# Hand-over of the first batch's key masks to the first attention chunks: semaphores and waits at the end of phase one

A Trainium2 kernel in raw Bass, reviewed for correctness before it was run.

## The reference

~~~python
import numpy as np
import jax
import jax.numpy as jnp
def _softmax(x, axis=-1):
    return jax.nn.softmax(x, axis=axis)
def _gelu(x):
    return jax.nn.gelu(x, approximate=True)
def _silu(x):
    return jax.nn.silu(x)
def _sigmoid(x):
    return jax.nn.sigmoid(x)
def _layernorm(x, axis=-1, eps=1e-05):
    m = jnp.mean(x, axis=axis, keepdims=True)
    v = jnp.var(x, axis=axis, keepdims=True)
    return (x - m) / jnp.sqrt(v + eps)
def _scatter_add(tgt, idx, src, axis=0):
    return tgt.at[idx].add(src)
def _segment_sum(src, seg, n):
    return jax.ops.segment_sum(src, seg, n)
kernel_name = 'mk_recurrent_d1_jaxref_r8_885042'
def setup_inputs(seed: int=0):
    np.random.seed(seed)
    _w = jnp.asarray
    def _L0_attn_setup():
        import jax, jax.numpy as jnp
        import numpy as np
        NUM_HEADS = 16
        NUM_UNITS = 128
        NEG = -2.0 ** 32 + 1.0
        EPS = 1e-08
        def _attention(x, Wq, bq, Wk, bk, Wv, bv, gamma, beta):
            B, T, C = x.shape
            H = NUM_HEADS
            U = NUM_UNITS
            dh = U // H
            Q = jax.nn.relu(x @ Wq + bq)
            K = jax.nn.relu(x @ Wk + bk)
            V = jax.nn.relu(x @ Wv + bv)
            Qh = Q.reshape(B, T, H, dh)
            Kh = K.reshape(B, T, H, dh)
            Vh = V.reshape(B, T, H, dh)
            scores = jnp.einsum('bqhd,bkhd->bhqk', Qh, Kh) / np.sqrt(dh)
            key_mask = jnp.sign(jnp.abs(jnp.sum(x, axis=-1)))
            scores = jnp.where(key_mask[:, None, None, :] == 0, NEG, scores)
            tril = jnp.tril(jnp.ones((T, T), dtype=scores.dtype))
            scores = jnp.where(tril[None, None, :, :] == 0, NEG, scores)
            attn = jax.nn.softmax(scores, axis=-1)
            query_mask = jnp.sign(jnp.abs(jnp.sum(x, axis=-1)))
            attn = attn * query_mask[:, None, :, None]
            out = jnp.einsum('bhqk,bkhd->bqhd', attn, Vh).reshape(B, T, U)
            out = out + x
            mean = jnp.mean(out, axis=-1, keepdims=True)
            var = jnp.mean((out - mean) ** 2, axis=-1, keepdims=True)
            normalized = (out - mean) / jnp.sqrt(var + EPS)
            return gamma * normalized + beta
        key = jax.random.key(seed)
        ks = jax.random.split(key, 8)
        B, T, C = (2, 256, 128)
        U = NUM_UNITS
        x = jax.random.normal(ks[0], (B, T, C), dtype=jnp.float32)
        s = 1.0 / np.sqrt(C)
        Wq = jax.random.normal(ks[1], (C, U), dtype=jnp.float32) * s
        Wk = jax.random.normal(ks[2], (C, U), dtype=jnp.float32) * s
        Wv = jax.random.normal(ks[3], (C, U), dtype=jnp.float32) * s
        bq = jnp.zeros((U,), dtype=jnp.float32)
        bk = jnp.zeros((U,), dtype=jnp.float32)
        bv = jnp.zeros((U,), dtype=jnp.float32)
        gamma = jnp.ones((U,), dtype=jnp.float32)
        beta = jnp.zeros((U,), dtype=jnp.float32)
        return {'x': x, 'Wq': Wq, 'bq': bq, 'Wk': Wk, 'bk': bk, 'Wv': Wv, 'bv': bv, 'gamma': gamma, 'beta': beta}
    _L0_attn_in = _L0_attn_setup()
    def _L0_ffn_setup():
        import jax, jax.numpy as jnp
        import numpy as np
        MICRO_BATCHES = 2
        TOP_K = 2
        NUM_EXPERTS = 8
        B, S, D = (4, 512, 128)
        H = 4 * D
        key = jax.random.key(seed)
        ks = jax.random.split(key, 8)
        s = 0.02
        return {'x': jax.random.normal(ks[0], (B, S, D), jnp.float32), 'ln_scale': jnp.ones((D,), jnp.float32), 'ln_bias': jnp.zeros((D,), jnp.float32), 'attn_w': jax.random.normal(ks[1], (D, D), jnp.float32) * s, 'attn_b': jnp.zeros((D,), jnp.float32), 'gate_w': jax.random.normal(ks[2], (NUM_EXPERTS, D), jnp.float32) * s, 'w1': jax.random.normal(ks[3], (NUM_EXPERTS, D, H), jnp.float32) * s, 'b1': jnp.zeros((NUM_EXPERTS, H), jnp.float32), 'w2': jax.random.normal(ks[4], (NUM_EXPERTS, H, D), jnp.float32) * s, 'b2': jnp.zeros((NUM_EXPERTS, D), jnp.float32), 'next_w': jax.random.normal(ks[5], (D, D), jnp.float32) * s, 'next_b': jnp.zeros((D,), jnp.float32)}
    _L0_ffn_in = _L0_ffn_setup()
    _d = {'L0_attn_x': _L0_attn_in['x'], 'L0_attn_Wq': _L0_attn_in['Wq'], 'L0_attn_bq': _L0_attn_in['bq'], 'L0_attn_Wk': _L0_attn_in['Wk'], 'L0_attn_bk': _L0_attn_in['bk'], 'L0_attn_Wv': _L0_attn_in['Wv'], 'L0_attn_bv': _L0_attn_in['bv'], 'L0_attn_gamma': _L0_attn_in['gamma'], 'L0_attn_beta': _L0_attn_in['beta'], 'L0_ffn_ln_scale': _L0_ffn_in['ln_scale'], 'L0_ffn_ln_bias': _L0_ffn_in['ln_bias'], 'L0_ffn_attn_w': _L0_ffn_in['attn_w'], 'L0_ffn_attn_b': _L0_ffn_in['attn_b'], 'L0_ffn_gate_w': _L0_ffn_in['gate_w'], 'L0_ffn_w1': _L0_ffn_in['w1'], 'L0_ffn_b1': _L0_ffn_in['b1'], 'L0_ffn_w2': _L0_ffn_in['w2'], 'L0_ffn_b2': _L0_ffn_in['b2'], 'L0_ffn_next_w': _L0_ffn_in['next_w'], 'L0_ffn_next_b': _L0_ffn_in['next_b']}
    _x0 = _d['L0_attn_x']
    _d['L0_attn_x'] = jax.random.normal(jax.random.fold_in(jax.random.key(seed), 1), (8, 512, 128), dtype=_x0.dtype)
    del _x0
    return _d
def reference(L0_attn_x, L0_attn_Wq, L0_attn_bq, L0_attn_Wk, L0_attn_bk, L0_attn_Wv, L0_attn_bv, L0_attn_gamma, L0_attn_beta, L0_ffn_ln_scale, L0_ffn_ln_bias, L0_ffn_attn_w, L0_ffn_attn_b, L0_ffn_gate_w, L0_ffn_w1, L0_ffn_b1, L0_ffn_w2, L0_ffn_b2, L0_ffn_next_w, L0_ffn_next_b):
    def _L0_attn_ref(x, Wq, bq, Wk, bk, Wv, bv, gamma, beta):
        import jax, jax.numpy as jnp
        import numpy as np
        NUM_HEADS = 16
        NUM_UNITS = 128
        NEG = -2.0 ** 32 + 1.0
        EPS = 1e-08
        def _attention(x, Wq, bq, Wk, bk, Wv, bv, gamma, beta):
            B, T, C = x.shape
            H = NUM_HEADS
            U = NUM_UNITS
            dh = U // H
            Q = jax.nn.relu(x @ Wq + bq)
            K = jax.nn.relu(x @ Wk + bk)
            V = jax.nn.relu(x @ Wv + bv)
            Qh = Q.reshape(B, T, H, dh)
            Kh = K.reshape(B, T, H, dh)
            Vh = V.reshape(B, T, H, dh)
            scores = jnp.einsum('bqhd,bkhd->bhqk', Qh, Kh) / np.sqrt(dh)
            key_mask = jnp.sign(jnp.abs(jnp.sum(x, axis=-1)))
            scores = jnp.where(key_mask[:, None, None, :] == 0, NEG, scores)
            tril = jnp.tril(jnp.ones((T, T), dtype=scores.dtype))
            scores = jnp.where(tril[None, None, :, :] == 0, NEG, scores)
            attn = jax.nn.softmax(scores, axis=-1)
            query_mask = jnp.sign(jnp.abs(jnp.sum(x, axis=-1)))
            attn = attn * query_mask[:, None, :, None]
            out = jnp.einsum('bhqk,bkhd->bqhd', attn, Vh).reshape(B, T, U)
            out = out + x
            mean = jnp.mean(out, axis=-1, keepdims=True)
            var = jnp.mean((out - mean) ** 2, axis=-1, keepdims=True)
            normalized = (out - mean) / jnp.sqrt(var + EPS)
            return gamma * normalized + beta
        return _attention(x, Wq, bq, Wk, bk, Wv, bv, gamma, beta)
    def _L0_ffn_ref(x, ln_scale, ln_bias, attn_w, attn_b, gate_w, w1, b1, w2, b2, next_w, next_b):
        import jax, jax.numpy as jnp
        import numpy as np
        MICRO_BATCHES = 2
        TOP_K = 2
        NUM_EXPERTS = 8
        B, S, D = (4, 512, 128)
        H = 4 * D
        b, s, d = x.shape
        flat = x.reshape(b * s, d)
        mu = jnp.mean(flat, axis=-1, keepdims=True)
        var = jnp.mean((flat - mu) ** 2, axis=-1, keepdims=True)
        xn = (flat - mu) * jax.lax.rsqrt(var + 1e-05) * ln_scale + ln_bias
        x_attn = xn @ attn_w.T + attn_b + flat
        logits = x_attn @ gate_w.T
        _vals, _idx = jax.lax.top_k(logits, TOP_K)
        e = w1.shape[0]
        n = b * s // (MICRO_BATCHES * e)
        xe = x_attn.reshape(MICRO_BATCHES, e, n, d)
        h = jax.nn.gelu(jnp.einsum('mend,edh->menh', xe, w1) + b1[None, :, None, :], approximate=False)
        eo = jnp.einsum('menh,ehd->mend', h, w2) + b2[None, :, None, :]
        eo = eo.reshape(b * s, d)
        out = jax.nn.gelu(eo @ next_w.T + next_b, approximate=False)
        return out.reshape(b, s, d)
    x = L0_attn_x
    xn = _layernorm(x, axis=-1)
    s = _L0_attn_ref(xn, L0_attn_Wq, L0_attn_bq, L0_attn_Wk, L0_attn_bk, L0_attn_Wv, L0_attn_bv, L0_attn_gamma, L0_attn_beta)
    g = _silu(_L0_ffn_ref(xn, L0_ffn_ln_scale, L0_ffn_ln_bias, L0_ffn_attn_w, L0_ffn_attn_b, L0_ffn_gate_w, L0_ffn_w1, L0_ffn_b1, L0_ffn_w2, L0_ffn_b2, L0_ffn_next_w, L0_ffn_next_b))
    x = x + s * g
    return x
_drawn_inputs = setup_inputs
def setup_inputs(seed=0):
    import zlib
    import numpy as np
    out = dict(_drawn_inputs(seed))
    spreads = {'L0_attn_bq': (0.0, 0.8),
     'L0_attn_bk': (0.0, 0.8),
     'L0_attn_bv': (0.0, 0.8),
     'L0_attn_gamma': (1.0, 0.6),
     'L0_attn_beta': (0.0, 0.8),
     'L0_ffn_ln_scale': (1.0, 0.6),
     'L0_ffn_ln_bias': (0.0, 0.8),
     'L0_ffn_attn_b': (0.0, 0.8),
     'L0_ffn_b1': (0.0, 0.8),
     'L0_ffn_b2': (0.0, 0.8),
     'L0_ffn_next_b': (0.0, 0.8)}
    factors = {'L0_attn_Wq': 8.0,
     'L0_attn_Wk': 8.0,
     'L0_attn_Wv': 8.0,
     'L0_ffn_attn_w': 8.0,
     'L0_ffn_w1': 8.0,
     'L0_ffn_w2': 8.0,
     'L0_ffn_next_w': 7.827}
    for name, (base, spread) in spreads.items():
        noise = np.random.default_rng([zlib.crc32(name.encode()), seed]).standard_normal(out[name].shape)
        drawn = base * np.exp(spread * noise) if base else spread * noise
        out[name] = jnp.asarray(drawn.astype(out[name].dtype))
    for name, factor in factors.items():
        out[name] = (out[name] * factor).astype(out[name].dtype)
    return out
~~~

## The kernel before

This version passed the check below.

Parts that the change does not touch are left out, as marked.

~~~python
from contextlib import ExitStack
import concourse.bass as bass
from concourse import mybir
F32 = mybir.dt.float32
BF16 = mybir.dt.bfloat16
I32 = mybir.dt.int32
ALU = mybir.AluOpType
ACT = mybir.ActivationFunctionType
AX = mybir.AxisListType
P = 128
B, T, C = 8, 512, 128
HEADS, DH = 16, 8
E, HID = 8, 512
MB = 2
NT = B * T // P
TB = T // P
STEPS = B // MB
MT = NT // MB
LOADS = ((0, 2 * TB), (2 * TB, 2 * TB), (4 * TB, NT - 4 * TB))
GROUPS = ((0, 4 * TB), (4 * TB, 2 * TB), (6 * TB, 2 * TB))
FIRST = {t0 // TB: k for k, (t0, n) in enumerate(GROUPS)}
EC = T // 2
HC = HID // P
G = 4
NG = HEADS // G
PARTS = 3
VW = DH + 1
SPLIT = PARTS * PARTS * DH
MROW = SPLIT
LIVE = MROW + 1 + PARTS
BLOCK = 3
BAR_ROWS = 48
STACK = LIVE + BAR_ROWS
assert BAR_ROWS * BLOCK >= P and STACK <= P
QROWS = PARTS * DH + 1 + PARTS
BAR_KEYS = (0.0, 2.0 ** -37, 2.0 ** 13, 2.0 ** 63)
BAR_QUERIES = (-2.0 ** 62, -2.0 ** 12, -2.0 ** -38)
STORES = (PARTS + 1, 2 * PARTS - 1)
BIG = 2.0 ** 100
HELD = 22
LATE_ROWS = {2: 6}
IDLE_PRODUCTS = 8
SCALE = float(DH) ** -0.5
RSQRT_SEED = 0x5F3759DF
TOP12 = -4096
class Tokens:
    def __init__(self, eng):
        self.eng, self.counts = eng, {}
    def next(self, sem, n=1):
        key = id(sem)
        count = self.counts.get(key, (sem, 0))[1] + n
        self.counts[key] = (sem, count)
        return count
    def settle(self):
        for sem, count in self.counts.values():
            self.eng.sem_inc(sem, -count)
        self.counts = {}
def rsqrt_newton(link, dve, y, t, a, steps):
    link(dve.tensor_scalar(t.bitcast(I32), a.bitcast(I32), 1, None, ALU.logical_shift_right))
    link(dve.tensor_scalar(y.bitcast(I32), t.bitcast(I32), -1, RSQRT_SEED, ALU.mult, ALU.add))
    for _ in range(steps):
        link(dve.tensor_tensor(t, y, y, ALU.mult))
        link(dve.tensor_tensor(t, t, a, ALU.mult))
        link(dve.tensor_scalar(t, t, -0.5, 1.5, ALU.mult, ALU.add))
        link(dve.tensor_tensor(y, y, t, ALU.mult))
def row_sum(link, dve, total, s16, s8, s4, s2, src):
    add = dve.tensor_tensor
    link(dve.tensor_reduce(s16, src.rearrange("p n (k l) -> p n l k", l=16), AX.X, ALU.add))
    v = s16.rearrange("p n (a b l) -> p n a b l", a=2, b=2)
    link(add(s8, v[:, :, :, 0, :], v[:, :, :, 1, :], ALU.add))
    link(add(s4, s8[:, :, 0, :], s8[:, :, 1, :], ALU.add))
    v = s4.rearrange("p n (a b) -> p n a b", b=2)
    link(add(s2, v[:, :, :, 0], v[:, :, :, 1], ALU.add))
    link(add(total, s2[:, :, 0], s2[:, :, 1], ALU.add))
def build(nc, x, wq, wk, wv, wattn, wnext, w1, w2, cols, rows, out):
    with ExitStack() as ctx:
        build_program(nc, ctx, x, wq, wk, wv, wattn, wnext, w1, w2, cols, rows, out)
def build_program(nc, ctx, x, wq, wk, wv, wattn, wnext, w1, w2, cols, rows, out):
    def sb(name, shape, dt=F32, where=ctx):
        return where.enter_context(nc.sbuf_tensor(name, shape, dt))
    def sem(name):
        return ctx.enter_context(nc.semaphore(name))
    x_tiles = x.rearrange("b (n p) c -> p (b n) c", p=P)
    out_tiles = out.rearrange("b (n p) c -> p (b n) c", p=P)
    q_dram = nc.dram_tensor("q_scratch", (B, QROWS, HEADS, T), BF16, kind="Internal").ap()
    k_dram = nc.dram_tensor("k_scratch", (B, 2 * PARTS - 1, DH, HEADS, T), BF16, kind="Internal").ap()
    mask_dram = nc.dram_tensor("mask_scratch", (NT, P), BF16, kind="Internal").ap()
    x_all = sb("x_all", [P, NT, C])
    xn_all = sb("xn_all", [P, NT, C])
    gate_all = sb("gate_all", [P, NT, C])
    v_all = sb("v_all", [P, NT, HEADS * VW])
    zero_all = sb("zero_all", [P, NT])
    live_all = sb("live_all", [P, NT])
    ones_b = sb("ones_b", [PARTS, T], BF16)
    ident = sb("ident", [P, P])
    ident_b = sb("ident_b", [P, P], BF16)
    bar_q = sb("bar_q", [BAR_ROWS, T], BF16)
    bar_k = sb("bar_k", [BAR_ROWS, T], BF16)
    q_fixed = sb("q_fixed", [HEADS, 1 + PARTS, T], BF16)
    rows_sb = sb("rows_sb", [P, 4, C])
    half = sb("half", [P, 2, C])
    mx = sb("mx", [P, 2, G, TB])
    UNIT_DMAS = 16 * (2 * PARTS + 1)
    w1_room, w2_room = sb("w1_room", [P, E * HID]), sb("w2_room", [P, E * HC * C])
    assert NG * G * T == 2 * E * HID == 2 * E * HC * C
    w1_sb = w1_room[:, :].rearrange("p (e h) -> p e h", e=E)
    w2_sb = w2_room[:, :].rearrange("p (e j d) -> p e j d", e=E, j=HC)
    def stack_of(room):
        return room[:, :].bitcast(BF16).rearrange("p (g h t) -> p g h t", g=NG, h=G)
    q_own, k_own = sb("q_own", [P, E * HID]), sb("k_own", [P, E * HID])
    qx, kx = [stack_of(q_own), stack_of(w1_room)], [stack_of(k_own), stack_of(w2_room)]
    stack_in = [[sem(f"stack_in{par}_{g}") for g in range(NG)] for par in range(2)]
    mask_in = sem("first_mask_in")
    fixed_in = [[sem(f"fixed_in{par}_{g}") for g in range(NG)] for par in range(2)]
    banks = ctx.enter_context(nc.psum_tensor("banks", [P, 8, 512], F32))
    def load_queries(sp, b, par, g):
        for r in range(PARTS):
            n = QROWS if r == PARTS - 1 else PARTS * DH
            src = q_dram[bass.ds(b, 1), 0:n, G * g:G * g + G, :].rearrange("b r h t -> (b r) (h t)")
            sp.dma_start(qx[par][PARTS * DH * r:PARTS * DH * r + n, g].rearrange("p h t -> p (h t)"),
                         src).then_inc(stack_in[par][g], 16)
    def load_keys(sp, b, par, g):
        for r in range(PARTS):
            src = k_dram[bass.ds(b, 1), r:r + PARTS, :, G * g:G * g + G, :].rearrange("b p d h t -> (b p d) (h t)")
            sp.dma_start(kx[par][PARTS * DH * r:PARTS * DH * (r + 1), g].rearrange("p h t -> p (h t)"),
                         src).then_inc(stack_in[par][g], 16)
    def load_mask(sp, b, par, g, done):
        src = mask_dram[bass.ds(b * TB, TB), :].rearrange("n t -> (n t)")
        sp.dma_start(kx[par][MROW:MROW + 1, g],
                     src.unsqueeze(0).unsqueeze(0).broadcast_to([1, G, T])).then_inc(done, 16)
    def load_fixed(sp, par, g):
        sp.dma_start(kx[par][MROW + 1:LIVE, g],
                     ones_b[:, :].unsqueeze(1).broadcast_to([PARTS, G, T])).then_inc(fixed_in[par][g], 16)
        for stack, bar in ((kx[par], bar_k), (qx[par], bar_q)):
            sp.dma_start(stack[LIVE:STACK, g],
                         bar[:, :].unsqueeze(1).broadcast_to([BAR_ROWS, G, T])).then_inc(fixed_in[par][g], 16)
    SCHUNKS = ([(3, (h,)) for h in range(G)] + [(2, (h,)) for h in range(G)]
               + [(1, (0, 1)), (1, (2, 3)), (0, tuple(range(G)))])
    NS = len(SCHUNKS)
    SLOTS, RING = 4, 3
    FIRST_CHUNKS = SLOTS
    S0, ST0, OT = 0, SLOTS, SLOTS + RING
    with ExitStack() as one:
        def s1(name, shape, dt=F32):
            return sb(name, shape, dt, one)
        wq_sb, wk_sb, wv_sb = s1("wq_sb", [P, C]), s1("wk_sb", [P, C]), s1("wv_sb", [P, C])
        wattn_sb, wnext_sb = s1("wattn_sb", [P, C]), s1("wnext_sb", [P, C])
        cols_sb = s1("cols_sb", [P, cols.shape[1]])
        bq, bk, ln_scale, ln_bias, attn_b = (cols_sb[:, k:k + 1] for k in range(5))
        b2 = [cols_sb[:, 5 + e:6 + e] for e in range(E)]
        b1 = [[cols_sb[:, 5 + E + HC * e + j:6 + E + HC * e + j] for j in range(HC)] for e in range(E)]
        ones_p = s1("ones_p", [P, P], BF16)
        bias_rest = s1("bias_rest", [P, 2, C])
        bias_part = s1("bias_part", [P, PARTS, 2, C], BF16)
        bias_rows = s1("bias_rows", [P, 2, C], BF16)
        s16, s8, s4 = s1("s16", [P, NT, 16]), s1("s8", [P, NT, 2, 4]), s1("s4", [P, NT, 4])
        s2 = s1("s2", [P, NT, 2])
        win = s1("win", [P, NT, 4])
        small = s1("small", [P, 16, NT])
        cen, work = xn_all, gate_all
        quo = s1("quo", [P, TB, C])
        qhi = s1("qhi", [P, TB, C])
        qlo = s1("qlo", [P, TB, C])
        xl_st = s1("xl_st", [P, 2, TB, C])
        shift = s1("shift", [P, NT])
        xnT = s1("xnT", [P, 2, T])
        xlT = s1("xlT", [P, T])
        xaT = s1("xaT", [P, T])
        hid = s1("hid", [P, 2, HC, EC])
        eoT = s1("eoT", [P, T])
        full = s1("full", [P, 2, T])
        rest = s1("rest", [P, 2, T])
        mask_b = s1("mask_b", [P, NT], BF16)
        maskT = s1("maskT", [NT, P], BF16)
        parts = s1("parts", [P, 2, 2, PARTS, T], BF16)
        TRX, TRL, QB, KB, VB, XB, H0B = range(7)
        x_in = [sem(f"x_in{k}") for k in range(len(LOADS))]
        rows_in, bias_ready = sem("rows_in"), sem("bias_ready")
        pool_self = sem("pool_self")
        w_in, w_ffn_in = sem("w_in"), sem("w_ffn_in")
        blank, consts = sem("blank"), sem("consts")
        bars_ready = sem("bars_ready")
        dve_self, act_self = sem("dve_self"), sem("act_self")
        xn_ready, sums_ready = sem("xn_ready"), sem("sums_ready")
        lanes_ready, seeds_ready = sem("lanes_ready"), sem("seeds_ready")
# ... lines 186 to 198 left out
        first_done = sem("first_done")
        mask_ready, maskT_done, maskT_ready, mask_out = (sem(n) for n in (
            "mask_ready", "maskT_done", "maskT_ready", "mask_out"))
        mean, var, a, v2, y, y2, t, t2, s, sh, sl, r, nr, rem, t3 = (small[:, k, :] for k in range(15))
        def store_queries(sp, i):
# ... lines 204 to 212 left out
        with nc.Block() as block:
# ... lines 214 to 240 left out
            def _(pool):
# ... lines 242 to 273 left out
                def bar_rows():
# ... lines 275 to 278 left out
                    for k in range(BLOCK - 1, -1, -1):
                        below(bar_q, k, BAR_QUERIES[k - 1] if k > 0 else 0.0)
                    below(bar_q, BLOCK - 1, 0.0, -1)
                    for bar in (bar_k, bar_q):
# ... lines 283 to 287 left out
                tt = pool.tensor_tensor
                def second_roots(group):
                    at = slice(group[0], group[0] + group[1])
                    for _ in range(3):
                        link(tt(t2[:, at], y2[:, at], y2[:, at], ALU.mult))
                        link(tt(t2[:, at], t2[:, at], v2[:, at], ALU.mult))
                        link(pool.tensor_scalar(t2[:, at], t2[:, at], -0.5, 1.5, ALU.mult, ALU.add))
                        link(tt(y2[:, at], y2[:, at], t2[:, at], ALU.mult))
                    if group == GROUPS[0]:
                        pool.wait_ge(root_done, 1)
                    link(tt(y2[:, at], y2[:, at], s[:, at], ALU.mult))
                def halves(x, hi, lo, u, w):
                    link(pool.tensor_scalar(u, x, 4097.0, None, ALU.mult))
                    link(tt(w, u, x, ALU.subtract))
                    link(tt(hi, u, w, ALU.subtract))
                    link(tt(lo, x, hi, ALU.subtract))
                def first_roots(tok, group):
                    at = slice(group[0], group[0] + group[1])
                    a_, y_, t_, u_, s_, sh_, sl_, rem_ = (v[:, at] for v in (a, y, t, t3, s, sh, sl, rem))
                    pool.wait_ge(seeds_ready, tok.next(seeds_ready))
                    for _ in range(3):
                        link(tt(t_, y_, y_, ALU.mult))
                        link(tt(t_, t_, a_, ALU.mult))
                        link(pool.tensor_scalar(t_, t_, -0.5, 1.5, ALU.mult, ALU.add))
                        link(tt(y_, y_, t_, ALU.mult))
                    link(tt(s_, a_, y_, ALU.mult))
                    halves(s_, sh_, sl_, t_, u_)
                    link(tt(t_, sh_, sh_, ALU.mult))
                    link(tt(rem_, a_, t_, ALU.subtract))
                    link(tt(t_, sh_, sl_, ALU.mult))
                    link(tt(t_, t_, t_, ALU.add))
                    link(tt(rem_, rem_, t_, ALU.subtract))
                    link(tt(t_, sl_, sl_, ALU.mult))
                    link(tt(rem_, rem_, t_, ALU.subtract))
                    link(tt(t_, rem_, y_, ALU.mult))
                    link(pool.tensor_scalar(t_, t_, 0.5, None, ALU.mult))
                    link(tt(s_, s_, t_, ALU.add))
                def root_halves(group):
                    at = slice(group[0], group[0] + group[1])
                    halves(s[:, at], sh[:, at], sl[:, at], t[:, at], t3[:, at])
                    pool.sem_inc(roots_ready, 1)
                def totals(tok, i):
                    at = slice(TB * i, TB * i + TB)
                    pool.wait_ge(lanes_ready, tok.next(lanes_ready))
                    v = s16[:, at, :].rearrange("p n (a b l) -> p n a b l", a=2, b=2)
                    link(tt(s8[:, at, :, :], v[:, :, :, 0, :], v[:, :, :, 1, :], ALU.add))
                    link(tt(s4[:, at, :], s8[:, at, 0, :], s8[:, at, 1, :], ALU.add))
                    v = s4[:, at, :].rearrange("p n (a b) -> p n a b", b=2)
                    link(tt(s2[:, at, :], v[:, :, :, 0], v[:, :, :, 1], ALU.add))
                    link(tt(rem[:, at], s2[:, at, 0], s2[:, at, 1], ALU.add))
                    link(pool.tensor_scalar(shift[:, at], rem[:, at], -1.0 / C, None, ALU.mult))
                    link(tt(shift[:, at], shift[:, at], y2[:, at], ALU.mult))
                    pool.sem_inc(sums_ready, 1)
                tok = Tokens(pool)
                for i in range(B):
                    if i == 0:
                        pool.wait_ge(seeds_ready, tok.next(seeds_ready))
                    if i in FIRST:
                        second_roots(GROUPS[FIRST[i]])
                    totals(tok, i)
                    if i == 2:
                        root_halves(GROUPS[1])
                    if i == 5:
                        root_halves(GROUPS[2])
                    if i == 1:
                        first_roots(tok, GROUPS[1])
                    if i == 4:
                        first_roots(tok, GROUPS[2])
                pool.wait_ge(maskT_ready, 1)
                pool.dma_start(mask_dram, maskT[:, :]).then_inc(mask_out, 16)
                pool.wait_ge(mask_out, 16)
                for g in range(NG):
                    load_mask(pool, 0, 0, g, mask_in)
                pool.wait_ge(mask_in, 16 * NG)
                for g in range(NG):
                    pool.sem_inc(stack_in[0][g], 16)
                pool.sem_inc(blank, -10)
            @block.vector
            def _(dve):
                chain = [0]
                def link(ins):
                    chain[0] += 1
                    ins.then_inc(dve_self, 1)
                    dve.wait_ge(dve_self, chain[0])
                tt = dve.tensor_tensor
                def means(group):
                    at = slice(group[0], group[0] + group[1])
                    xg = x_all[:, at, :]
                    row_sum(link, dve, mean[:, at], s16[:, at, :], s8[:, at, :, :], s4[:, at, :], s2[:, at, :], xg)
                    link(dve.tensor_scalar(mean[:, at], mean[:, at], 1.0 / C, None, ALU.mult))
                def centred(group):
                    t0, n = group
                    at = slice(t0, t0 + n)
                    xg = x_all[:, at, :]
                    link(tt(cen[:, at, :], xg, mean[:, at].unsqueeze(2).broadcast_to([P, n, C]), ALU.subtract))
                def variances(group):
                    at = slice(group[0], group[0] + group[1])
                    link(tt(work[:, at, :], cen[:, at, :], cen[:, at, :], ALU.mult))
                    link(dve.tensor_reduce(win[:, at, :], work[:, at, :].rearrange("p n (w k) -> p n w k", k=32),
                                           AX.X, ALU.add))
                    link(tt(var[:, at], win[:, at, 0], win[:, at, 1], ALU.add))
                    link(tt(var[:, at], var[:, at], win[:, at, 2], ALU.add))
                    link(tt(var[:, at], var[:, at], win[:, at, 3], ALU.add))
                    link(dve.tensor_scalar(a[:, at], var[:, at], 1.0 / C, 1e-5, ALU.mult, ALU.add))
                    link(dve.tensor_scalar(v2[:, at], var[:, at], (1.0 + 1e-5) / C, 1e-5 * 1e-5, ALU.mult, ALU.add))
                def seeds(group):
                    at = slice(group[0], group[0] + group[1])
                    both, bits, first = small[:, 2:4, at], small[:, 6:8, at], small[:, 4:6, at]
                    link(dve.tensor_scalar(bits.bitcast(I32), both.bitcast(I32), 1, None, ALU.logical_shift_right))
                    link(dve.tensor_scalar(first.bitcast(I32), bits.bitcast(I32), -1, RSQRT_SEED, ALU.mult, ALU.add))
                    dve.sem_inc(seeds_ready, 1)
                def roots(group):
                    at = slice(group[0], group[0] + group[1])
                    a_, y_, t_, s_, sh_, sl_, r_, nr_, rem_ = (v[:, at] for v in (a, y, t, s, sh, sl, r, nr, rem))
                    seeds(group)
                    for _ in range(3):
                        link(tt(t_, y_, y_, ALU.mult))
                        link(tt(t_, t_, a_, ALU.mult))
                        link(dve.tensor_scalar(t_, t_, -0.5, 1.5, ALU.mult, ALU.add))
                        link(tt(y_, y_, t_, ALU.mult))
                    link(tt(s_, a_, y_, ALU.mult))
                    link(dve.tensor_scalar(sh_.bitcast(I32), s_.bitcast(I32), TOP12, None, ALU.bitwise_and))
                    link(tt(sl_, s_, sh_, ALU.subtract))
                    link(tt(t_, sh_, sh_, ALU.mult))
                    link(tt(rem_, a_, t_, ALU.subtract))
                    link(tt(t_, sh_, sl_, ALU.mult))
                    link(dve.scalar_tensor_tensor(out=rem_, in0=t_, scalar=-2.0, in1=rem_, op0=ALU.mult, op1=ALU.add))
                    link(tt(t_, sl_, sl_, ALU.mult))
                    link(tt(rem_, rem_, t_, ALU.subtract))
                    link(tt(t_, rem_, y_, ALU.mult))
                    link(dve.scalar_tensor_tensor(out=s_, in0=t_, scalar=0.5, in1=s_, op0=ALU.mult, op1=ALU.add))
                    link(dve.tensor_scalar(sh_.bitcast(I32), s_.bitcast(I32), TOP12, None, ALU.bitwise_and))
                    link(tt(sl_, s_, sh_, ALU.subtract))
                    link(dve.reciprocal(r_, s_))
                    link(dve.tensor_scalar(nr_, r_, -1.0, None, ALU.mult))
                    dve.sem_inc(root_done, 1)
                def inverses(tok, group):
                    at = slice(group[0], group[0] + group[1])
                    dve.wait_ge(roots_ready, tok.next(roots_ready))
                    link(dve.reciprocal(r[:, at], s[:, at]))
                    link(dve.tensor_scalar(nr[:, at], r[:, at], -1.0, None, ALU.mult))
                def quotients(i):
                    tiles = slice(TB * i, TB * i + TB)
                    cu, wu = cen[:, tiles, :], work[:, tiles, :]
                    link(tt(quo[:, :, :], cu, r[:, tiles].unsqueeze(2).broadcast_to([P, TB, C]), ALU.mult))
                    link(dve.tensor_scalar(qhi[:, :, :].bitcast(I32), quo[:, :, :].bitcast(I32), TOP12, None, ALU.bitwise_and))
# ... lines 434 to 510 left out
            def _(act):
# ... lines 512 to 567 left out
                for i in range(B):
                    n, last = i % STEPS, i == B - 1
                    if i > 0:
                        split(tok, i, 0)
                        split(tok, i, 1)
                        values_out(tok, i)
                    if last:
                        act.wait_ge(maskT_done, 1)
                        act.activation(maskT[:, :], banks[:, TRX, :].bitcast(BF16)[0:NT, 0:P],
                                       ACT.Copy).then_inc(maskT_ready, 1)
                    for h in range(2):
                        bank = H0B if h == 0 else QB
                        for j in range(HC):
                            if j % 2 == 0:
                                act.wait_ge(h_done, tok.next(h_done))
                            ins = act.activation(hid[:, h, j, :],
                                                 banks[:, bank + j // 2, EC * (j % 2):EC * (j % 2) + EC],
                                                 ACT.Gelu, bias=b1[2 * n + h][j])
                        ins.then_inc(hid_ready, 1)
                    if last:
                        mids(tok, i)
                    if not last:
                        second_norm(tok, i + 1)
                    act.wait_ge(eo_done, tok.next(eo_done))
                    for h in range(2):
                        ins = act.activation(eoT[:, EC * h:EC * h + EC], banks[:, XB, EC * h:EC * h + EC],
                                             ACT.Identity, bias=b2[2 * n + h])
                    ins.then_inc(eoT_ready, 1)
                    if not last:
                        second_out(tok)
                        norm_out(tok, i + 1)
                    gelu_out(tok, i)
            @block.tensor
            def _(pe):
                mm = pe.matmul
                pe.wait_ge(w_in, 16 * 6)
                pe.wait_ge(consts, 2)
                def normed(tok, i):
                    pe.wait_ge(xn_ready, tok.next(xn_ready))
                    for k in range(TB):
                        ins = pe.transpose(banks[:, TRX, P * k:P * k + P], xn_all[:, TB * i + k, :], ident[:, :])
                    ins.then_inc(trx_done, 1)
                def second_normed(tok, i):
                    pe.wait_ge(xl_ready, tok.next(xl_ready))
                    for k in range(TB):
                        ins = pe.transpose(banks[:, TRL, P * k:P * k + P], xl_st[:, i % 2, k, :], ident[:, :])
                    ins.then_inc(trl_done, 1)
                def projections(tok, i):
                    xT = xnT[:, i % 2, :]
                    mm(banks[:, QB, :], wq_sb[:, :], xT, start=True, stop=True).then_inc(q_done, 1)
                    mm(banks[:, KB, :], wk_sb[:, :], xT, start=True, stop=True).then_inc(k_done, 1)
                    pe.wait_ge(vb_free, tok.next(vb_free))
                    bias_first(0)
                    for k in range(TB):
                        ins = mm(banks[:, VB, P * k:P * k + P], xT[:, P * k:P * k + P], wv_sb[:, :],
                                 start=False, stop=(k == TB - 1))
                    ins.then_inc(v_done, 1)
                def attn_product(tok, n):
                    pe.wait_ge(xlT_ready, tok.next(xlT_ready))
                    mm(banks[:, XB, :], wattn_sb[:, :], xlT[:, :], start=True, stop=False)
                    if n > 0:
                        pe.wait_ge(xnT_ready, tok.next(xnT_ready))
                    mm(banks[:, XB, :], ident[:, :], xnT[:, n % 2, :], start=False, stop=True).then_inc(xa_done, 1)
                def bias_first(row):
                    return mm(banks[:, VB, :], ones_p[:, :],
                              bias_rows[:, row:row + 1, :].broadcast_to([P, TB, C]), start=True, stop=False)
                def hold(n, bank=TRX):
                    for _ in range(n):
                        mm(banks[:, bank, :], ones_p[:, :], bias_rows[:, 0:1, :].broadcast_to([P, TB, C]),
                           start=True, stop=True)
                def first_chunks():
                    pe.wait_ge(fixed_in[0][0], 48)
                    pe.wait_ge(stack_in[0][0], UNIT_DMAS)
                    pe.wait_ge(maskT_ready, 1)
                    for c in range(FIRST_CHUNKS):
                        q, heads = SCHUNKS[c]
                        w = P * (q + 1)
                        for k, h in enumerate(heads):
                            o = banks[:, S0 + c, w * k:w * k + w]
                            if q > 0:
                                mm(o[:, 0:w - P], qx[0][0:LIVE, 0, h, P * q:P * q + P], kx[0][0:LIVE, 0, h, 0:w - P],
                                   start=True, stop=True)
                            ins = mm(o[:, w - P:w], qx[0][0:STACK, 0, h, P * q:P * q + P],
                                     kx[0][0:STACK, 0, h, w - P:w], start=True, stop=True)
                        ins.then_inc(first_done, 1)
                def next_product():
                    pe.wait_ge(eoT_ready, tok.next(eoT_ready))
                    bias_first(1).then_inc(w2_done, 1)
                    for k in range(TB):
                        ins = mm(banks[:, VB, P * k:P * k + P], eoT[:, P * k:P * k + P], wnext_sb[:, :],
                                 start=False, stop=(k == TB - 1))
                    ins.then_inc(next_done, 1)
                tok = Tokens(pe)
                pe.wait_ge(bias_ready, 1)
                pe.wait_ge(root_done, 1)
                hold(HELD)
                normed(tok, 0)
                pe.wait_ge(xnT_ready, tok.next(xnT_ready))
                projections(tok, 0)
                second_normed(tok, 0)
                attn_product(tok, 0)
                for i in range(B):
                    n = i % STEPS
                    if i > 0:
                        projections(tok, i)
                    if i == B - 1:
                        pe.wait_ge(mask_ready, 1)
                        pe.transpose(banks[:, TRX, :].bitcast(BF16)[0:NT, 0:P], mask_b[:, :],
                                     ident_b[:, :]).then_inc(maskT_done, 1)
                    pe.wait_ge(xaT_ready, tok.next(xaT_ready))
                    if i == 0:
                        pe.wait_ge(w_ffn_in, 32)
                    for h in range(2):
                        bank = H0B if h == 0 else QB
                        if h == 1:
                            pe.wait_ge(vb_free, tok.next(vb_free))
                        for j in range(HC):
                            ins = mm(banks[:, bank + j // 2, EC * (j % 2):EC * (j % 2) + EC],
                                     w1_sb[:, 2 * n + h, P * j:P * j + P], xaT[:, EC * h:EC * h + EC],
                                     start=True, stop=True)
                            if j % 2 == 1:
                                ins.then_inc(h_done, 1)
                    for h in range(2):
                        pe.wait_ge(hid_ready, tok.next(hid_ready))
                        for j in range(HC):
                            ins = mm(banks[:, XB, EC * h:EC * h + EC], w2_sb[:, 2 * n + h, j, :],
                                     hid[:, h, j, :], start=(j == 0), stop=(j == HC - 1))
                    ins.then_inc(eo_done, 1)
                    if i < B - 1:
                        hold(LATE_ROWS.get(i + 1, 0))
                        second_normed(tok, i + 1)
                        normed(tok, i + 1)
                    else:
                        first_chunks()
                    next_product()
                    if i < B - 1:
                        attn_product(tok, i + 1)
                hold(IDLE_PRODUCTS, XB)
    with ExitStack() as two:
        def s2b(name, shape, dt=F32):
            return sb(name, shape, dt, two)
        KCHUNKS = ([((0, (h,)),) for h in range(G)] + [((2, (0, 1)),), ((2, (2, 3)),)]
                   + [((1, (h,)), (3, (h,))) for h in range(G)])
        NK = len(KCHUNKS)
        EARLY, LATE = ((0, 2), 6), ((1, 3), NK)
        KPLACE = {}
# ... lines 714 to 720 left out
        UNITS = B * NG
        def released(u):
            return SLOTS - FIRST_CHUNKS + NS * (u + 1) + max(0, (u - 2) // 2)
        def shown(u, j):
            ahead = 1 if j < 4 or u == UNITS - 1 else 2
            return RING + ahead + (NK + 1) * u + j + 1
        VP = 2 * VW
# ... lines 728 to 757 left out
        with nc.Block() as block:
            @block.sync
            def _(sp):
# ... lines 761 to 764 left out
                def load(b, par, g):
                    load_queries(sp, b, par, g)
                    load_keys(sp, b, par, g)
                    load_mask(sp, b, par, g, stack_in[par][g])
                def batch(tok, b):
                    par, last = b % 2, b == B - 1
# ... lines 771 to 805 left out
            def _(pool):
# ... lines 807 to 835 left out
                def gate_in(tok, b):
                    gel, into = gate_all[:, b * TB:b * TB + TB, :], last_gate if b == B - 1 else gate
                    pool.wait_ge(tanh_ready, tok.next(tanh_ready))
                    link(tt(into[:, :, :], into[:, :, :], gel, ALU.mult))
# ... lines 840 to 889 left out
            def _(dve):
# ... lines 891 to 973 left out
                for u in range(2):
                    for c in range(FIRST_CHUNKS if u == 0 else 0, NS):
                        chunk(tok, u, c)
                for b in range(B):
                    batch(tok, b)
            @block.scalar
            def _(act):
# ... lines 981 to 990 left out
                def tanh_of(tok, b):
                    if b < B - 1:
                        act.wait_ge(gate_free, tok.next(gate_free))
                    act.activation((last_gate if b == B - 1 else gate)[:, :, :], gate_all[:, b * TB:b * TB + TB, :], ACT.Tanh,
                                   scale=0.5).then_inc(tanh_ready, 1)
                def output(tok):
# ... lines 997 to 1026 left out
            def _(pe):
# ... lines 1028 to 1037 left out
                def chunk(tok, par, u, c):
                    q, heads = SCHUNKS[c]
                    g, w = u % NG, P * (q + 1)
                    by = par if u < NG else 1 - par
                    bank = slot(tok)
                    for i, h in enumerate(heads):
# ... lines 1044 to 1067 left out
                def values(u, part):
# ... lines 1069 to 1071 left out
                    for k in blocks:
                        n = T - P * k
                        for h in range(G):
                            ins = mm(banks[32 * h:32 * h + VP, OT, P * k:T], vg[:, g, k, h, :],
                                     pt[:, KPLACE[k, h]:KPLACE[k, h] + n], start=(k == 0 and g % 2 == 0),
                                     stop=(k == TB - 1 and g % 2 == 1), skip_group_check=True)
                    ins.then_inc(early_free if part is EARLY else late_free if g % 2 == 0 else ot_done, 1)
                def outputs(tok):
                    bank = slot(tok)
# ... lines 1081 to 1084 left out
                def batch(tok, b):
                    par, first, last = b % 2, b == 0, b == B - 1
                    for g in range(NG):
# ... lines 1088 to 1090 left out
                        if ahead:
                            if u + 2 < 2 * NG:
                                pe.wait_ge(fixed_in[(u + 2) // NG][(u + 2) % NG], 48)
                            loaded = stack_in[par if g + 2 < NG else 1 - par][(g + 2) % NG]
                            pe.wait_ge(loaded, tok.next(loaded, UNIT_DMAS))
                            chunk(tok, par, g + 2, 0)
                        keys(tok, par, g, 0)
# ... lines 1098 to 1136 left out
                for u in range(2):
                    pe.wait_ge(fixed_in[0][u], 48)
                    pe.wait_ge(stack_in[0][u], tok.next(stack_in[0][u], UNIT_DMAS))
                    for c in range(FIRST_CHUNKS if u == 0 else 0, NS):
                        chunk(tok, 0, u, c)
                        mm(banks[:, ST0 + RING - 1, :], qx[0][0:LIVE, u, 0, 0:P], kx[0][0:LIVE, u, 0, :],
# ... lines 1143 to 1147 left out
_COLS = ["L0_attn_bq", "L0_attn_bk", "L0_ffn_ln_scale", "L0_ffn_ln_bias", "L0_ffn_attn_b"]
_ROWS = ["L0_attn_bv", "L0_ffn_next_b", "L0_attn_gamma", "L0_attn_beta"]
def kernel(**inputs):
# ... lines 1151 to 1165 left out
    for name, v in arrays.items():
        v = np.ascontiguousarray(v)
        maps[f"in_{name}_dram"] = v
        args.append(nc.dram_tensor(f"in_{name}_dram", v.shape, mybir.dt.from_np(v.dtype), kind="ExternalInput").ap())
    args.append(nc.dram_tensor("out_0_dram", (B, T, C), F32, kind="ExternalOutput").ap())
# ... lines 1171 to 1174 left out
~~~

## The change

The first score products need only head group 0, yet they wait until Pool has loaded the mask rows of all four groups and credited the stack semaphores. The change gives group 0's mask load its own semaphore, `first_mask_in`, and keeps `mask_in` for the other three groups. The Tensor engine then waits for the query and key loads of group 0 and for that one mask row, so it can start `first_chunks` earlier. The explicit wait on `maskT_ready` is dropped because the mask load already follows it.

~~~diff
--- before.py
+++ after.py
@@ -109,9 +109,9 @@
         return room[:, :].bitcast(BF16).rearrange("p (g h t) -> p g h t", g=NG, h=G)
     q_own, k_own = sb("q_own", [P, E * HID]), sb("k_own", [P, E * HID])
     qx, kx = [stack_of(q_own), stack_of(w1_room)], [stack_of(k_own), stack_of(w2_room)]
     stack_in = [[sem(f"stack_in{par}_{g}") for g in range(NG)] for par in range(2)]
-    mask_in = sem("first_mask_in")
+    first_mask_in, mask_in = sem("first_mask_in"), sem("next_masks_in")
     fixed_in = [[sem(f"fixed_in{par}_{g}") for g in range(NG)] for par in range(2)]
     banks = ctx.enter_context(nc.psum_tensor("banks", [P, 8, 512], F32))
     def load_queries(sp, b, par, g):
         for r in range(PARTS):
@@ -356,10 +356,11 @@
                 pool.wait_ge(maskT_ready, 1)
                 pool.dma_start(mask_dram, maskT[:, :]).then_inc(mask_out, 16)
                 pool.wait_ge(mask_out, 16)
                 for g in range(NG):
-                    load_mask(pool, 0, 0, g, mask_in)
-                pool.wait_ge(mask_in, 16 * NG)
+                    load_mask(pool, 0, 0, g, first_mask_in if g == 0 else mask_in)
+                pool.wait_ge(first_mask_in, 16)
+                pool.wait_ge(mask_in, 16 * (NG - 1))
                 for g in range(NG):
                     pool.sem_inc(stack_in[0][g], 16)
                 pool.sem_inc(blank, -10)
             @block.vector
@@ -636,10 +637,10 @@
                         mm(banks[:, bank, :], ones_p[:, :], bias_rows[:, 0:1, :].broadcast_to([P, TB, C]),
                            start=True, stop=True)
                 def first_chunks():
                     pe.wait_ge(fixed_in[0][0], 48)
-                    pe.wait_ge(stack_in[0][0], UNIT_DMAS)
-                    pe.wait_ge(maskT_ready, 1)
+                    pe.wait_ge(stack_in[0][0], UNIT_DMAS - 16)
+                    pe.wait_ge(first_mask_in, 16)
                     for c in range(FIRST_CHUNKS):
                         q, heads = SCHUNKS[c]
                         w = P * (q + 1)
                         for k, h in enumerate(heads):
~~~

## The check

The check is the build for the chip, then a run in the instruction-level simulator with its race detector on. The run must end, and the outputs must be finite and agree with the reference within bounds. The ways it can end:

A. it passes
B. a data race: two accesses to the same memory (SBUF, PSUM or DRAM) that nothing orders, a PSUM bank conflict among them
C. a semaphore race: a wait that different increments can meet, or an increment or clear that is not ordered with a wait and can change what the wait sees
D. deadlock or hang: instructions wait on each other for ever, whether the build finds the cycle, the simulator stops, or the run times out
E. NaN or inf turns up in an output or on the way
F. wrong values: finite, but they differ from the reference by more than the check allows
G. a read of memory that was never written or still holds another tile's data, or an access out of bounds
H. the build refuses the kernel: no space, an operand or instruction that the hardware rules do not allow, or a check of the builder such as low-precision accumulation
I. the chip stops the program with an error

## The review, before the run

**Semaphore counts.** `UNIT_DMAS = 16 * (2 * PARTS + 1)` is 112. For group 0 of parity 0, the visible helpers account for it as follows:
- `load_queries` issues three DMAs, adding 48 to `stack_in[0][0]`.
- `load_keys` issues three DMAs, adding another 48.
- Pool adds the last 16 with `pool.sem_inc(stack_in[0][g], 16)`.

`first_mask_in` receives one DMA, 16, and both waits on it ask for 16. `mask_in` now receives three DMAs, 48, and Pool waits `16 * (NG - 1)` = 48. Both are full counts with nothing concurrent left over. A left-out line that still takes 64 off `mask_in` would break this, but none is shown.

**The wait on `stack_in[0][0]`.** Before, PE waited for 112, the sum of every increment in this round. Only one set of increments could meet it.

Now PE waits for `UNIT_DMAS - 16` = 96, while the same semaphore still receives 112. The author means the 96 to be the six query and key DMAs. Pool's 16 counts just as well: five finished DMAs (80) plus Pool's 16 is also 96. With the sixth load at 0 of 16, the count would let PE pass. Partial counts of several loads can mix with Pool's 16 in the same way.

**Does anything order Pool's 16 against that wait?** Two orders would make it safe.
- Pool after all six loads: Pool's chain is `maskT_ready`, `mask_out`, `first_mask_in`, `mask_in`. `maskT_ready` comes from ScalarE after `maskT_done`, PE's transpose of `mask_b`. No visible link waits for the query or key loads; they report only through `stack_in`. DMA completion is not FIFO either, so issue order alone does not help.
- Pool after PE's wait: Pool waits for nothing that PE signals after the 96. PE's next wait, `pe.wait_ge(first_mask_in, 16)`, follows a mask load but does not hold Pool back.

So the increment is concurrent with the wait. The Trainium skill's DMA page says an intermediate count does not tell which bytes have landed. The separate semaphore for mask 0 avoids exactly this on `mask_in`; the same ambiguity was introduced on `stack_in[0][0]`. In a typical run the loads were probably issued much earlier and the numbers come out right, but the race detector judges order, not luck.

**PSUM bank 0.** Dropping `pe.wait_ge(maskT_ready, 1)` looks risky, since `S0 + 0` is bank `TRX`, which ScalarE reads into `maskT`. The order survives: ScalarE, `maskT_ready`, Pool, `mask_out`, the mask-0 DMA, `first_mask_in`, PE. Banks 2 and 3 (`QB`, `KB`) last held the h = 1 hidden products, and PE's `hid_ready` waits cover ScalarE's reads of them.

**Mask row.** `kx[0][MROW:MROW + 1, 0]` is written by the load now on `first_mask_in` and read after PE's wait. `first_chunks` touches only group 0, so groups 1 to 3 may still be in flight. The constant and bar rows are covered by `fixed_in[0][0]` at 48, a full count.

**Mask DRAM.** Pool waits `mask_out` before any load from `mask_dram`. Unchanged and safe.

**Phase two.** PE waits again for `tok.next(stack_in[0][u], UNIT_DMAS)`, 112, before the remaining chunks. That is a full count and includes Pool's credit, so the counter stays consistent.

**Deadlock.** The new PE waits need no more than the old ones did. Pool's two waits are met by its own DMAs.

**Shapes, numerics, resources.** No operand changes. One extra semaphore is added.

Least trust: `pe.wait_ge(stack_in[0][0], UNIT_DMAS - 16)` beside Pool's unordered `sem_inc` on the same semaphore. A detector could instead report the consequence, a read of the stacks unordered with a load, as a data race.

Chances: A 15%, B 9%, C 71%, D 1%, E 1%, F 1%, G 1%, H 1%, I 0%.

Forecast: C

## The result

The version failed with a semaphore race.

~~~text
SemaphoreRace: Pool (I-565) increments semaphore 100:stack_in0_0 from 96 to 112 and is not ordered after PE (I-1851)'s wait for it >= 96, which can be met by SP (I-107) (incremented it to 16), SP (I-108) (incremented it to 32), SP (I-109) (incremented it to 48), SP (I-110) (incremented it to 64), SP (I-111) (incremented it to 80), SP (I-112) (incremented it to 96) and also by SP (I-108) (incremented it to 32), SP (I-109) (incremented it to 48), SP (I-110) (incremented it to 64), SP (I-111) (incremented it to 80), SP (I-112) (incremented it to 96) and this update: on hardware the wait may pass after either.
~~~

## The repair

A later version passed the same check. Against the failing version:

~~~diff
--- before.py
+++ after.py
@@ -352,21 +352,20 @@
                     if i == 1:
                         first_roots(tok, GROUPS[1])
                     if i == 4:
                         first_roots(tok, GROUPS[2])
                 pool.wait_ge(maskT_ready, 1)
                 pool.dma_start(mask_dram, maskT[:, :]).then_inc(mask_out, 16)
                 pool.wait_ge(mask_out, 16)
                 for g in range(NG):
                     load_mask(pool, 0, 0, g, first_mask_in if g == 0 else mask_in)
-                pool.wait_ge(first_mask_in, 16)
                 pool.wait_ge(mask_in, 16 * (NG - 1))
-                for g in range(NG):
+                for g in range(1, NG):
                     pool.sem_inc(stack_in[0][g], 16)
                 pool.sem_inc(blank, -10)
             @block.vector
             def _(dve):
                 chain = [0]
                 def link(ins):
                     chain[0] += 1
                     ins.then_inc(dve_self, 1)
                     dve.wait_ge(dve_self, chain[0])
@@ -634,18 +633,19 @@
                               bias_rows[:, row:row + 1, :].broadcast_to([P, TB, C]), start=True, stop=False)
                 def hold(n, bank=TRX):
                     for _ in range(n):
                         mm(banks[:, bank, :], ones_p[:, :], bias_rows[:, 0:1, :].broadcast_to([P, TB, C]),
                            start=True, stop=True)
                 def first_chunks():
                     pe.wait_ge(fixed_in[0][0], 48)
                     pe.wait_ge(stack_in[0][0], UNIT_DMAS - 16)
                     pe.wait_ge(first_mask_in, 16)
+                    pe.sem_inc(stack_in[0][0], 16)
                     for c in range(FIRST_CHUNKS):
                         q, heads = SCHUNKS[c]
                         w = P * (q + 1)
                         for k, h in enumerate(heads):
                             o = banks[:, S0 + c, w * k:w * k + w]
                             if q > 0:
                                 mm(o[:, 0:w - P], qx[0][0:LIVE, 0, h, P * q:P * q + P], kx[0][0:LIVE, 0, h, 0:w - P],
                                    start=True, stop=True)
                             ins = mm(o[:, w - P:w], qx[0][0:STACK, 0, h, P * q:P * q + P],
~~~

## Which parts matter

Each of these was run through the same check:

- only the part of the repair at lines 361 to 363 (from `pool.wait_ge(first_mask_in, 16)`) of the failing version: deadlocked ("DeadlockException: Deadlock detected! / simulate(): machine quiescent with 30 timeline(s) still parked — deadlock: /   core 0 I-1898: parked on SemWait { wait: SyncWait { sync_type: semaphore, id: 173, ant_name: Some("mT_ready"), wait_mode: sem_ge_imm, wait_value: Some(1), wait_reg: None }, receive_overhead_ns: 0 }")
- only the part of the repair at lines 643 to 643 (from `for c in range(FIRST_CHUNKS):`) of the failing version: failed with a semaphore race, as before

## Why

**The fault.** Two lines disagree about what the count on `stack_in[0][0]` means. In `first_chunks`, PE now runs `pe.wait_ge(stack_in[0][0], UNIT_DMAS - 16)`. `UNIT_DMAS` is 16 * (2 * 3 + 1) = 112, so PE waits for 96. Pool still runs `pool.sem_inc(stack_in[0][g], 16)` for g = 0, on the same semaphore, and the change left that line alone.

The 96 is meant to be six loads of 16: three from `load_queries` and three from `load_keys`. The message lists them as SP I-107 to I-112. Seven contributions of 16 can reach the semaphore, and any six of them make 96. The message gives one such other set: I-108 to I-112 (80) and Pool's update (16), with I-107 missing.

**Why nothing orders them.** Pool reaches its `sem_inc` after `maskT_ready`, `mask_out`, `first_mask_in` and `mask_in`. In the printed code none of these depends on the six stack loads, which report only through `stack_in`. In the other direction, PE's 96-wait signals nothing that Pool waits for. PE's following `pe.wait_ge(first_mask_in, 16)` holds PE back but not Pool.

In the run Pool's update came last, "from 96 to 112". The check objected because Pool's update was not ordered after PE's wait, not because stale data was seen.

The version before waited for 112, the sum of all seven contributions. Only one set could meet it.

**What the repair does.** It has two halves, and both are needed.

- Pool's loop becomes `for g in range(1, NG):`, so Pool no longer touches `stack_in[0][0]`. Only the six SP loads can raise the semaphore to 96, and 96 is their full sum.
- PE adds `pe.sem_inc(stack_in[0][0], 16)` after the three waits of `first_chunks`, so this increment is ordered after the 96-wait by PE's program order. It restores the 112 that PE's wait in the second phase expects: `pe.wait_ge(stack_in[0][u], tok.next(stack_in[0][u], UNIT_DMAS))`.

**What the part runs decide.** With only PE's increment added, Pool's stays and the run fails with a semaphore race as before. So Pool's half of the repair is needed against the race, and the removed group 0 credit is its only edit that touches this semaphore.

With only Pool's half, the run deadlocks. In code order, the waiter is PE's second-phase wait for 112 at u = 0. The missing increment is Pool's g = 0 credit at the end of the first phase, which no longer exists, so the count stays at 96. The timeline the message prints is parked on `mT_ready`, semaphore 173, whose lines are left out. That it is stuck behind PE's wait is an inference from the counts.

This is a cure. The mask row is guarded by `first_mask_in`, the six loads by a full 96, and no foreign increment can stand in for a load.

**What is not settled.** The repair also drops `pool.wait_ge(first_mask_in, 16)`. After the repair Pool credits only groups 1 to 3, and `mask_in` covers those, so the dropped wait appears to have no part in the race. Keeping it beside the other edits was not run. The split of `mask_in` into two semaphores and the removal of PE's `maskT_ready` wait stay in the passing version and are not the cause.

## On a chip

By the count alone, PE could pass the wait with up to 16 of the loads' 96 counts missing; whether query or key rows could still be missing then depends on lines that are left out. This rests on the code's arithmetic and on the DMA page of the Trainium skill, which says that loads in flight on one semaphore can fill a count early and that an intermediate value does not tell which bytes have landed.

## The review in hindsight

The review named the cause and chose the right letter. The deciding step was to count contributions instead of accepting what the number was meant to stand for: "five finished DMAs (80) plus Pool's 16 is also 96". That is the alternative set the tool printed. It then tried both orders that could have made the wait safe and closed each with Pool's chain of waits and PE's next wait.

It also noted that the second-phase 112 "includes Pool's credit". The run of Pool's half alone shows why that matters: without a replacement credit the program deadlocks.

One small gap: the PSUM paragraph covers banks 0, 2 and 3, but `first_chunks` also writes bank 1 (`TRL`), which it does not mention. The `xlT_ready` wait in `attn_product` is the visible candidate for that order. The repaired version passed with that bank use unchanged.

## What to carry to other kernels

When a wait is lowered to less than the full sum of a semaphore's increments, list every contributor and ask whether another subset reaches the new threshold. Check that each increment left out of the threshold cannot stand in for a counted one, because it is ordered after the wait or after every increment the wait counts; a separate semaphore for its data does not help while the old credit still goes to the shared one. If the credit is removed, search for later waits that still count it: here removing it without a replacement deadlocked. Letting the waiting engine add the credit itself, after its waits, kept both totals right.
